# A change to a kernel

A Trainium2 kernel in Tile for eight cores. Each change is traced through the code before it is run; then its result is given, and at the end why.

## The inputs

From the reference program:

~~~python
kernel_name = 'mk_perceiver_d1_seqx_r2_e246e9'
~~~

The reference program's inputs, by name, type and shape, before any split over the cores:

~~~text
x: bfloat16 [8, 64, 512]
ctx_1024: bfloat16 [8, 1601, 512]
L0_xattn_Wq: bfloat16 [512, 512]
L0_xattn_bq: bfloat16 [512]
L0_xattn_Wk: bfloat16 [512, 512]
L0_xattn_bk: bfloat16 [512]
L0_xattn_Wv: bfloat16 [512, 512]
L0_xattn_bv: bfloat16 [512]
L0_xattn_Wo: bfloat16 [512, 512]
L0_xattn_bo: bfloat16 [512]
L0_attn_Wk: bfloat16 [512, 64]
L0_attn_Wv: bfloat16 [512, 64]
L0_attn_Wq: bfloat16 [8, 512, 64]
L0_attn_Wp: bfloat16 [512, 512]
L0_attn_bp: bfloat16 [512]
L0_ffn_rW: bfloat16 [512, 8]
L0_ffn_rb: bfloat16 [8]
L0_ffn_W1: bfloat16 [8, 512, 2048]
L0_ffn_b1: bfloat16 [8, 2048]
L0_ffn_W2: bfloat16 [8, 2048, 512]
L0_ffn_b2: bfloat16 [8, 512]
L0_ffn_sW1: bfloat16 [2, 512, 2048]
L0_ffn_sb1: bfloat16 [2, 2048]
L0_ffn_sW2: bfloat16 [2, 2048, 512]
L0_ffn_sb2: bfloat16 [2, 512]
~~~

## The kernel

This version passes the check below. Parts that the changes do not touch are left out, as marked.

~~~python
import concourse.bass as bass
from concourse import mybir
from concourse.masks import make_identity
F32 = mybir.dt.float32
BF = mybir.dt.bfloat16
ACT = mybir.ActivationFunctionType
ALU = mybir.AluOpType
AX = mybir.AxisListType
CORES = ("core_a", "core_b", "hbm")
PAIR4 = ("core_b", "hbm")
E = 512
NKV = 1601
NT = 13
NEG = -1.0e30
# ... lines 15 to 28 left out
def kv_rows(i):
    return 128 if i < 12 else 65
def kernel(tc, ins, outs):
# ... lines 32 to 36 left out
    with (
        tc.sbuf_pool(name="const", bufs=1) as cp,
        tc.sbuf_pool(name="wts", bufs=1) as wp,
    ):
        ident = cp.tile([128, 128], BF, name="ident")
        make_identity(nc, ident[:])
        ones = cp.tile([1, 128], BF, name="ones")
        nc.gpsimd.memset(ones[:], 1.0)
        eps = cp.tile([64, 1], F32, name="eps")
        nc.gpsimd.memset(eps[:], EPS)
        x_sb = cp.tile([64, E], BF, name="x_sb")
        ctx = wp.tile([128, NT, E], BF, name="ctx")
        body = g["ctx_1024"][0, 0:1536, :].rearrange("(p n) e -> p n e", n=12)
        def load_nat(name, eng):
            t = wp.tile([128, 4, E], BF, name="nat_" + name)
            eng.dma_start(out=t[:], in_=g[name][:, :].rearrange("(o p) e -> p o e", p=128))
            return t
        nc.scalar.dma_start(out=x_sb[:], in_=g["x"][0, :, :])
        wk = load_nat("L0_xattn_Wk", nc.sync)
        nc.scalar.dma_start(out=ctx[:, 0:2, :], in_=body[:, 0:2, :])
        nc.sync.dma_start(out=ctx[:, 2:4, :], in_=body[:, 2:4, :])
        wq = load_nat("L0_xattn_Wq", nc.scalar)
        wv = load_nat("L0_xattn_Wv", nc.sync)
        for a in range(4, 12, 4):
            nc.sync.dma_start(out=ctx[:, a : a + 4, :], in_=body[:, a : a + 4, :])
        nc.sync.dma_start(out=ctx[0:65, 12, :], in_=g["ctx_1024"][0, 1536:NKV, :])
        wo = load_nat("L0_xattn_Wo", nc.sync)
        def bcast(name, ap, n):
            t = cp.tile([n, E], BF, name=name)
            nc.gpsimd.dma_start(out=t[:], in_=ap.partition_broadcast(n))
            return t
        def row(name, ap):
            t = cp.tile([1, E], BF, name=name)
            nc.gpsimd.dma_start(out=t[:], in_=ap)
            return t
        def cols(name, ap, n):
            t = cp.tile([128, n], BF, name=name)
            nc.gpsimd.dma_start(out=t[:], in_=ap.rearrange("(o p) -> p o", p=128))
            f = cp.tile([128, n], F32, name=name + "f")
            nc.gpsimd.tensor_copy(f[:], t[:])
            return f
        bk = cols("bk", g["L0_xattn_bk"][:], 4)
        bq = cols("bq", g["L0_xattn_bq"][:], 4)
        bvr = row("bvr", g["L0_xattn_bv"][:][None, :])
        bvp = cp.tile([1, 2, 2, 4, 32], BF, name="bvp")
        for f in range(2):
            nc.gpsimd.tensor_copy(
                bvp[:, f], bvr[:].rearrange("p (f g e d) -> p f e g d", f=2, g=4, e=2)[:, f]
            )
        bo = row("bo", g["L0_xattn_bo"][:][None, :])
        bp = row("bp", g["L0_attn_bp"][:][None, :])
        b1 = cols("b1", g["L0_ffn_b1"][0, :], 16)
        sb1 = cols("sb1", g["L0_ffn_sb1"][0, :], 4)
        b2 = bcast("b2", g["L0_ffn_b2"][0, :], 128)
        sb2 = row("sb2", g["L0_ffn_sb2"][0, :][None, :])
        rb = cp.tile([128, 8], BF, name="rb")
        nc.gpsimd.dma_start(out=rb[:], in_=g["L0_ffn_rb"][:].partition_broadcast(128))
        awk = wp.tile([128, 4, 64], BF, name="awk")
        nc.sync.dma_start(out=awk[:], in_=g["L0_attn_Wk"][:, :].rearrange("(k p) d -> p k d", p=128))
        awv = wp.tile([128, 4, 64], BF, name="awv")
        nc.sync.dma_start(out=awv[:], in_=g["L0_attn_Wv"][:, :].rearrange("(k p) d -> p k d", p=128))
        awq = wp.tile([128, 4, 8, 64], BF, name="awq")
        for k in range(4):
            nc.sync.dma_start(
                out=awq[:, k, :, :],
                in_=g["L0_attn_Wq"][:, k * 128 : (k + 1) * 128, :].rearrange("h p d -> p h d"),
            )
        awp = wp.tile([128, 4, E], BF, name="awp")
        nc.sync.dma_start(out=awp[:], in_=g["L0_attn_Wp"][:, :].rearrange("(k p) d -> p k d", p=128))
        rw = wp.tile([128, 4, 8], BF, name="rw")
        nc.sync.dma_start(out=rw[:], in_=g["L0_ffn_rW"][:, :].rearrange("(k p) d -> p k d", p=128))
        sw1 = wp.tile([128, 4, E], BF, name="sw1")
        nc.sync.dma_start(out=sw1[:], in_=g["L0_ffn_sW1"][0, :, :].rearrange("(k p) d -> p k d", p=128))
        sw2 = wp.tile([128, 4, E], BF, name="sw2")
        nc.sync.dma_start(out=sw2[:], in_=g["L0_ffn_sW2"][0, :, :].rearrange("(k p) d -> p k d", p=128))
        w1 = wp.tile([128, 4, 2048], BF, name="w1")
        for k in range(4):
            nc.sync.dma_start(out=w1[:, k, :], in_=g["L0_ffn_W1"][0, k * 128 : (k + 1) * 128, :])
        w2 = wp.tile([128, 16, E], BF, name="w2")
        for k in range(0, 16, 4):
            nc.sync.dma_start(
# ... lines 118 to 290 stand in the diff
                    wo[:, :, (c // 2) * 256 : (c // 2) * 256 + 256].rearrange(
# ... lines 292 to 311 stand in the diff
                nc.gpsimd.affine_select(
                    out=mask[64 * h2 : 64 * h2 + 64],
                    in_=mask[64 * h2 : 64 * h2 + 64],
                    compare_op=ALU.is_ge,
                    fill=NEG,
                    base=0,
                    pattern=[[0, 4], [-1, 64]],
                    channel_multiplier=1,
# ... lines 320 to 347 stand in the diff
                    op=ALU.mult,
                )
# ... lines 350 to 389 stand in the diff
                start=True,
# ... lines 391 to 419 stand in the diff
                    bias=nmx[:, a : a + 1],
                    scale=512.0**-0.5,
# ... lines 422 to 461 stand in the diff
            (recv,) = cc.sems
            n = cc.remote_dma_broadcast_einops(every[:], mine[:], remote_sem=recv, repeat="R p k t -> S p R k t")
            cc.wait_inc(recv, n, acquire=[every[:]])
        with (
            tc.sbuf_pool(name="fo", bufs=1) as fp,
            tc.sbuf_pool(name="fa", bufs=1) as xp,
            tc.sbuf_pool(name="fs", bufs=2) as sp,
            tc.psum_pool(name="pf", bufs=3) as pm,
        ):
            part = [fp.tile([128, E], BF, name=f"part{j}") for j in range(4)]
            red = [fp.tile([16, E], BF, name=f"red{j}") for j in range(4)]
            fin = [fp.tile([16, E], BF, name=f"fin{j}") for j in range(4)]
            allf = [fp.tile([16, 8, E], BF, name=f"allf{j}") for j in range(4)]
            sw2h = xp.tile([128, 4, E], BF, name="sw2h")
            nc.gpsimd.tensor_scalar(sw2h[:], sw2[:], 0.5, None, op0=ALU.mult)
            hs = xp.tile([128, 4, 4, 8, 16], BF, name="hs")
            for o in range(4):
                p = pm.tile([128, 512], F32, name="p_h", tag="h")
                for k in range(4):
                    nc.tensor.matmul(
                        p[:].rearrange("p (r t) -> p r t", t=64),
                        sw1[:, k, o * 128 : (o + 1) * 128],
                        every[:, :, k, :],
                        start=k == 0,
                        stop=k == 3,
                    )
                nc.scalar.activation(
                    hs[:, o].rearrange("p j r a -> p r j a"),
                    p[:].rearrange("p (r j a) -> p r j a", j=4, a=16),
                    ACT.Gelu,
                    bias=sb1[:, o : o + 1],
                )
            wts = xp.tile([128, 4], F32, name="wts")
            xc = xp.tile([128, 4, 4, 128], BF, name="xc")
            for j in range(4):
                nc.vector.tensor_copy(
                    xc[:, j].rearrange("p k (r t) -> p r k t", t=16), every[:, :, :, 16 * j : 16 * j + 16]
                )
            pgt = pm.tile([128, 4, 8], F32, name="pgt", tag="g", bufs=1)
            for j in range(4):
                for k in range(4):
                    nc.tensor.matmul(pgt[:, j, :], xc[:, j, k, :], rw[:, k, :], start=k == 0, stop=k == 3)
            gt = xp.tile([128, 4, 8], F32, name="gt")
            nc.vector.tensor_tensor(gt[:], pgt[:], rb[:, None, :].broadcast_to([128, 4, 8]), op=ALU.add)
            m8 = xp.tile([128, 4, 8], F32, name="m8")
            for j in range(4):
                nc.vector.max(m8[:, j, :], gt[:, j, :])
            ge = xp.tile([128, 4], F32, name="ge")
            nc.vector.tensor_copy(ge[:, :, None], gt[:, :, bass.ds(pid, 1)])
            sel = xp.tile([128, 4], F32, name="sel")
            nc.vector.tensor_tensor(sel[:], ge[:], m8[:, :, 1], op=ALU.is_ge)
            msum = xp.tile([128, 4], F32, name="msum")
            nc.vector.tensor_tensor(msum[:], m8[:, :, 0], m8[:, :, 1], op=ALU.add)
            dlt = xp.tile([128, 4], F32, name="dlt")
            nc.vector.scalar_tensor_tensor(dlt[:], ge[:], 2.0, msum[:], op0=ALU.mult, op1=ALU.subtract)
            th = xp.tile([128, 4], F32, name="th")
            nc.scalar.activation(th[:], dlt[:], ACT.Tanh, scale=0.5)
            nc.vector.tensor_scalar(th[:], th[:], 0.5, 0.5, op0=ALU.mult, op1=ALU.add)
            nc.vector.tensor_tensor(wts[:], th[:], sel[:], op=ALU.mult)
            h = xp.tile([128, 16, 4, 8, 16], BF, name="h")
            ysh = xp.tile([128, 4, E], F32, name="ysh")
            def hidden(o):
                p = pm.tile([128, 512], F32, name="p_h2", tag="h")
                for k in range(4):
                    nc.tensor.matmul(
                        p[:].rearrange("p (r t) -> p r t", t=64),
                        w1[:, k, o * 128 : (o + 1) * 128],
                        every[:, :, k, :],
                        start=k == 0,
                        stop=k == 3,
                    )
                nc.scalar.activation(
                    h[:, o].rearrange("p j r a -> p r j a"),
                    p[:].rearrange("p (r j a) -> p r j a", j=4, a=16),
                    ACT.Gelu,
                    bias=b1[:, o : o + 1],
                )
            def shared_out(j):
                p1 = pm.tile([128, 512], F32, name="p_s", tag="s", bufs=1)
                nc.tensor.matmul(p1[:], ones[:], sb2h[:], start=True, stop=False)
# ... lines 542 to 545 left out
                nc.vector.scalar_tensor_tensor(
                    ysh[:, j, :], b2[:], wts[:, j : j + 1], p1[:], op0=ALU.mult, op1=ALU.add
# ... lines 548 to 552 left out
            for j in range(4):
                p2 = pm.tile([128, 512], F32, name="p_y", tag="y", bufs=2)
# ... lines 555 to 558 left out
                nc.vector.scalar_tensor_tensor(
                    part[j][:], p2[:], wts[:, j : j + 1], ysh[:, j, :], op0=ALU.mult, op1=ALU.add
# ... lines 561 to 566 left out
                ) as cc:
                    r1, r2 = cc.sems
                    n = cc.remote_dma_broadcast_einops(
                        red[j][:], part[j][:], remote_sem=r1, reduce="R (S a) f -> S a f", op=ALU.add
                    )
                    cc.wait_inc(r1, n, acquire=[red[j][:]], acquire_for_writing=[part[j][:]])
                    nc.vector.tensor_tensor(fin[j][:], red[j][:], x2r[:, j, :], op=ALU.add)
# ... lines 574 to 581 left out
~~~

## The check

Each version is built for the chip and then run in the instruction-level simulator with its race detector on. The run must end, and the outputs must be finite and agree with the reference within bounds. A version can fail by a data race, a semaphore race, a deadlock, NaN or inf, wrong values, a read of memory that it has not written, or a refusal by the build. The simulator fills memory that was never written with NaN and refuses most reads of bytes that still belong to an earlier tile. Tile gives a tile its slot at its first write; tiles of one tag take their slots in the order in which the code first writes them, while other ready work may be reordered; a deadlock over slots is found when the kernel is built.

## Change 1, to the kernel above

~~~diff
--- before.py
+++ after.py
@@ -118,173 +118,198 @@
                 out=w2[:, k : k + 4, :],
                 in_=g["L0_ffn_W2"][0, k * 128 : (k + 4) * 128, :].rearrange("(k p) d -> p k d", p=128),
             )
-        def layernorm(pool, src, outp, tag):
-            st = pool.tile([64, 6], F32, name="st_" + tag)
-            mv = pool.tile([64, 2], F32, name="mv_" + tag)
-            nc.vector.bn_stats(out=st[:], in_=src)
-            nc.vector.bn_aggr(out=mv[:], in_=st[:])
-            lv = pool.tile([64, 1], F32, name="lv_" + tag)
-            nc.scalar.activation(lv[:], mv[:, 1:2], ACT.Ln, bias=eps[:])
-            rs = pool.tile([64, 1], F32, name="rs_" + tag)
-            nc.scalar.activation(rs[:], lv[:], ACT.Exp, scale=-0.5)
-            nm = pool.tile([64, 1], F32, name="nm_" + tag)
-            nc.vector.scalar_tensor_tensor(nm[:], mv[:, 0:1], -1.0, rs[:], op0=ALU.mult, op1=ALU.mult)
-            nc.vector.tensor_scalar(
-                outp[:, 0:256], src[:, 0:256], mv[:, 0:1], rs[:], op0=ALU.subtract, op1=ALU.mult
-            )
-            nc.scalar.activation(outp[:, 256:512], src[:, 256:512], ACT.Identity, bias=nm[:], scale=rs[:])
         mine = cp.tile([128, 4, 64], BF, name="mine")
         every = cp.tile([128, 8, 4, 64], BF, name="every")
         x2b = cp.tile([64, E], BF, name="x2b")
         x2r = cp.tile([16, 4, E], BF, name="x2r")
+        V, A, T = nc.vector, nc.scalar, nc.tensor
+        def layernorm(pool, src, tag, between=None):
+            st = pool.tile([64, 6], F32, name="st_" + tag)
+            mv = pool.tile([64, 2], F32, name="mv_" + tag)
+            V.bn_stats(out=st[:], in_=src)
+            V.bn_aggr(out=mv[:], in_=st[:])
+            lv = pool.tile([64, 1], F32, name="lv_" + tag)
+            A.activation(lv[:], mv[:, 1:2], ACT.Ln, bias=eps[:])
+            rs = pool.tile([64, 1], F32, name="rs_" + tag)
+            A.activation(rs[:], lv[:], ACT.Exp, scale=-0.5)
+            if between is not None:
+                between()
+            nm = pool.tile([64, 1], F32, name="nm_" + tag)
+            V.scalar_tensor_tensor(nm[:], mv[:, 0:1], -1.0, rs[:], op0=ALU.mult, op1=ALU.mult)
+            ya = pool.tile([64, 256], BF, name="ya_" + tag)
+            yb = pool.tile([64, 256], BF, name="yb_" + tag)
+            A.activation(yb[:], src[:, 256:512], ACT.Identity, bias=nm[:], scale=rs[:])
+            V.tensor_scalar(ya[:], src[:, 0:256], mv[:, 0:1], rs[:], op0=ALU.subtract, op1=ALU.mult)
+            return ya, yb
         with (
             tc.sbuf_pool(name="xa", bufs=1) as xp,
             tc.sbuf_pool(name="xs", bufs=3) as sp,
             tc.psum_pool(name="pmm", bufs=3) as pm,
+            tc.manual_schedule(
+                engines={mybir.EngineType.PE, mybir.EngineType.Activation, mybir.EngineType.DVE}
+            ),
         ):
             def fill(w, m, n):
+                if n == 0:
+                    return
                 junk = pm.tile([128, 512], F32, name="junk", tag="sc")
                 for _ in range(n):
-                    nc.tensor.matmul(
+                    T.matmul(
                         junk[0 : w.shape[1], 0 : m.shape[1]], w, m, start=True, stop=True, skip_group_check=True
                     )
+            def copy(eng, dst, src):
+                if eng is A:
+                    A.copy(dst, src)
+                else:
+                    V.tensor_copy(dst, src)
             zero = xp.tile([128, 512], BF, name="zero")
-            nc.vector.memset(zero[:], 0.0)
-            fill(zero[:, 0:128], zero[:], 7)
-            flip = [0]
-            def evac(dst, src):
-                flip[0] += 1
-                if flip[0] % 2:
-                    nc.vector.tensor_copy(dst, src)
-                else:
-                    nc.scalar.copy(dst, src)
-            def transpose_w(nat, name, perm=False):
-                t = xp.tile([128, 4, E], BF, name="T_" + name, tag="T_wq" if name == "wo" else "T_" + name)
-                for c in range(4):
-                    p = pm.tile([128, E], BF, name="mm_b", tag="mm")
-                    for o in range(4):
-                        if perm:
-                            src = nat[:, o, c].rearrange("p g d -> p (g d)")
-                        else:
-                            src = nat[:, o, c * 128 : (c + 1) * 128]
-                        nc.tensor.transpose(p[:, o * 128 : (o + 1) * 128], src, ident[:])
-                    evac(t[:, c, :], p[:])
-                return t
+            V.memset(zero[:], 0.0)
+            vv = xp.tile([128, NT, 8, 66], BF, name="v")
+            V.memset(vv[:, :, :, 64:66], 1.0)
+            qbd = xp.tile([128, 4, 256], BF, name="qbd")
+            V.memset(qbd[:], 0.0)
+            wT = {
+                n: xp.tile([128, 4, E], BF, name="T_" + n, tag="T_wq" if n == "wo" else "T_" + n)
+                for n in ("wk", "wq", "wv", "wo")
+            }
             ctxT = xp.tile([128, 4, NT * 128], BF, name="ctxT")
             kT = xp.tile([128, 4, NT * 128], BF, name="kT")
-            v = xp.tile([128, NT, 8, 66], BF, name="v")
-            nc.vector.memset(v[:, :, :, 64:66], 1.0)
-            qbd = xp.tile([128, 4, 256], BF, name="qbd")
-            nc.vector.memset(qbd[:], 0.0)
-            def ctx_transpose(i):
+            wop = xp.tile([128, 4, 4, 4, 32], BF, name="wop")
+            def wt_job(nat, name, c, eng, tag="mm"):
+                p = pm.tile([128, E], BF, name="mm_b", tag=tag)
+                for o in range(4):
+                    if name == "wo":
+                        src = nat[:, o, c].rearrange("p g d -> p (g d)")
+                    else:
+                        src = nat[:, o, c * 128 : (c + 1) * 128]
+                    T.transpose(p[:, o * 128 : (o + 1) * 128], src, ident[:])
+                return lambda: copy(eng, wT[name][:, c, :], p[:])
+            def ctx_job(i, eng, tag="mm"):
                 r = kv_rows(i)
-                p = pm.tile([128, 4, 128], BF, name="mm_c", tag="mm")
+                p = pm.tile([128, 4, 128], BF, name="mm_c", tag=tag)
                 for c in range(4):
-                    nc.tensor.transpose(
-                        p[:, c, 0:r], ctx[0:r, i, c * 128 : (c + 1) * 128], ident[0:r, 0:r]
-                    )
-                nc.vector.tensor_copy(ctxT[:, :, i * 128 : i * 128 + r], p[:, :, 0:r])
-            def k_part(c, o):
+                    T.transpose(p[:, c, 0:r], ctx[0:r, i, c * 128 : (c + 1) * 128], ident[0:r, 0:r])
+                return lambda: copy(eng, ctxT[:, :, i * 128 : i * 128 + r], p[:, :, 0:r])
+            def k_job(c, o):
                 lo = c * 512
                 w = min(512, NKV - lo)
                 p = pm.tile([128, 512], F32, name="mm_k", tag="mm")
                 for k in range(4):
-                    nc.tensor.matmul(
+                    T.matmul(
                         p[:, 0:w],
-                        wkT[:, k, o * 128 : (o + 1) * 128],
+                        wT["wk"][:, k, o * 128 : (o + 1) * 128],
                         ctxT[:, k, lo : lo + w],
                         start=k == 0,
                         stop=k == 3,
                     )
-                nc.scalar.activation(kT[:, o, lo : lo + w], p[:, 0:w], ACT.Identity, bias=bk[:, o : o + 1])
-            def v_tile(i):
+                return lambda: A.activation(
+                    kT[:, o, lo : lo + w], p[:, 0:w], ACT.Identity, bias=bk[:, o : o + 1]
+                )
+            def v_job(i):
                 r = kv_rows(i)
                 p = pm.tile([128, 512], F32, name="mm_v", tag="mm")
                 for k in range(4):
-                    nc.tensor.matmul(
+                    T.matmul(
                         p[0:r, :],
                         ctxT[:, k, i * 128 : i * 128 + r],
-                        wvT[:, k, :],
+                        wT["wv"][:, k, :],
                         start=k == 0,
                         stop=k == 3,
                     )
-                src = p[0:r, :].rearrange("p (a d) -> p a d", d=64)
-                nc.vector.tensor_copy(v[0:r, i, :, 0:64], src)
-            wkT = transpose_w(wk, "wk")
-            fill(wk[:, 3, 0:128], wk[:, 3, :], 4)
+                return lambda: V.tensor_copy(
+                    vv[0:r, i, :, 0:64], p[0:r, :].rearrange("p (a d) -> p a d", d=64)
+                )
+            fill(zero[:, 0:128], zero[:], 7)
+            ev = [wt_job(wk, "wk", c, V if c % 2 == 0 else A) for c in range(3)]
+            e3 = wt_job(wk, "wk", 3, A, "sc")
+            def early():
+                ev[0]()
+                ev[1]()
+                ev[2]()
+            xa0, xb0 = layernorm(xp, x_sb[:], "0", early)
+            e3()
+            fill(wk[:, 3, 0:128], wk[:, 3, :], 3)
             for i in range(4):
-                ctx_transpose(i)
-            fill(ctx[:, 3, 0:128], ctx[:, 3, :], 4)
-            xln = xp.tile([64, E], BF, name="xln")
-            layernorm(xp, x_sb[:], xln[:], "0")
-            wqT = transpose_w(wq, "wq")
+                ctx_job(i, V if i % 2 == 0 else A, "sc" if i % 2 else "mm")()
+            for c in range(4):
+                wt_job(wq, "wq", c, V if c % 2 == 0 else A, "sc" if c % 2 else "mm")()
             xT = xp.tile([128, 4, 64], BF, name="xT")
             p = pm.tile([128, 4, 64], BF, name="mm_x", tag="mm")
             for c in range(4):
-                nc.tensor.transpose(p[:, c, :], xln[:, c * 128 : (c + 1) * 128], ident[0:64, 0:64])
-            nc.vector.tensor_copy(xT[:], p[:])
-            p = pm.tile([128, 4, 64], F32, name="mm_q", tag="mm")
+                T.transpose(p[:, c, :], (xa0, xb0)[c // 2][:, (c % 2) * 128 : (c % 2) * 128 + 128], ident[0:64, 0:64])
+            V.tensor_copy(xT[:], p[:])
+            ke = [k_job(0, 0)]
+            pq_ = pm.tile([128, 4, 64], F32, name="mm_q", tag="sc")
             for o in range(4):
                 for k in range(4):
-                    nc.tensor.matmul(
-                        p[:, o, :],
-                        wqT[:, k, o * 128 : (o + 1) * 128],
+                    T.matmul(
+                        pq_[:, o, :],
+                        wT["wq"][:, k, o * 128 : (o + 1) * 128],
                         xT[:, k, :],
                         start=k == 0,
                         stop=k == 3,
                     )
+            ke[0]()
             qb = xp.tile([128, 4, 64], F32, name="qb")
-            nc.vector.tensor_tensor(qb[:], p[:], bq[:, :, None].broadcast_to([128, 4, 64]), op=ALU.add)
+            V.tensor_tensor(qb[:], pq_[:], bq[:, :, None].broadcast_to([128, 4, 64]), op=ALU.add)
             for j in range(4):
-                nc.vector.tensor_scalar(
+                V.tensor_scalar(
                     qbd[32 * j : 32 * j + 32, :, 64 * j : 64 * j + 64],
                     qb[32 * j : 32 * j + 32, :, :],
                     32.0**-0.5,
                     None,
                     op0=ALU.mult,
                 )
-            for o in range(4):
-                k_part(0, o)
+            for o in range(1, 4):
+                k_job(0, o)()
             av = pm.tile([128, 2, 512], F32, name="av", tag="av", bufs=1)
-            def scores(i):
+            U = 2 * NT
+            stiles = {}
+            psc = {}
+            rtiles = {}
+            def sc(u):
+                i, hf = u // 2, u % 2
                 r = kv_rows(i)
-                s = sp.tile([128, 1024], BF, name="s")
-                for hf in range(2):
-                    pp = pm.tile([128, 512], F32, name="sc", tag="sc")
-                    for gg in range(2):
-                        gi = hf * 2 + gg
-                        nc.tensor.matmul(
-                            pp[0:r, gg * 256 : gg * 256 + 256],
-                            kT[:, gi, i * 128 : i * 128 + r],
-                            qbd[:, gi, :],
-                            start=True,
-                            stop=True,
-                        )
-                    t = sp.tile([128, 512], BF, name="t")
-                    if (2 * i + hf) % 5 == 4:
-                        nc.scalar.activation(t[0:r], pp[0:r], ACT.Relu, scale=-1.0)
-                    else:
-                        nc.vector.tensor_scalar(t[0:r], pp[0:r], -1.0, 0.0, op0=ALU.mult, op1=ALU.max)
-                    ln = sp.tile([128, 512], F32, name="ln")
-                    nc.scalar.activation(ln[0:r], t[0:r], ACT.Ln, bias=1.0)
-                    rr = sp.tile([128, 512], BF, name="rr")
-                    nc.scalar.activation(rr[0:r], ln[0:r], ACT.Exp, scale=-1.0)
-                    nc.vector.scalar_tensor_tensor(
-                        s[0:r, hf * 512 : hf * 512 + 512], pp[0:r], 1.0, rr[0:r], op0=ALU.add, op1=ALU.max
-                    )
-                return s
-            def attend(i, s):
+                pp = pm.tile([128, 512], F32, name="sc", tag="sc")
+                for gg in range(2):
+                    gi = hf * 2 + gg
+                    T.matmul(
+                        pp[0:r, gg * 256 : gg * 256 + 256],
+                        kT[:, gi, i * 128 : i * 128 + r],
+                        qbd[:, gi, :],
+                        start=True,
+                        stop=True,
+                    )
+                psc[u] = pp
+            def pre(u):
+                r = kv_rows(u // 2)
+                pp = psc[u]
+                t = sp.tile([128, 512], BF, name="t")
+                if u % 5 == 4:
+                    A.activation(t[0:r], pp[0:r], ACT.Relu, scale=-1.0)
+                else:
+                    V.tensor_scalar(t[0:r], pp[0:r], -1.0, 0.0, op0=ALU.mult, op1=ALU.max)
+                ln = sp.tile([128, 512], F32, name="ln")
+                A.activation(ln[0:r], t[0:r], ACT.Ln, bias=1.0)
+                rr = sp.tile([128, 512], BF, name="rr")
+                A.activation(rr[0:r], ln[0:r], ACT.Exp, scale=-1.0)
+                rtiles[u] = rr
+            def post(u):
+                r = kv_rows(u // 2)
+                s = sp.tile([128, 512], BF, name="s", bufs=14)
+                V.scalar_tensor_tensor(s[0:r], psc[u][0:r], 1.0, rtiles[u][0:r], op0=ALU.add, op1=ALU.max)
+                stiles[u] = s
+            def attend(i):
                 r = kv_rows(i)
                 for a in range(8):
-                    nc.tensor.matmul(
+                    T.matmul(
                         av[:, a // 4, (a % 4) * 65 : (a % 4) * 65 + 65],
-                        s[0:r, a * 128 : a * 128 + 128],
-                        v[0:r, i, a, 0:65],
+                        stiles[2 * i + a // 4][0:r, (a % 4) * 128 : (a % 4) * 128 + 128],
+                        vv[0:r, i, a, 0:65],
                         start=(i == 0 and a % 4 == 0),
                         stop=(i == NT - 1 and a % 4 == 3),
                         skip_group_check=True,
                     )
-            wop = xp.tile([128, 4, 4, 4, 32], BF, name="wop")
             for c in range(4):
                 nc.gpsimd.tensor_copy(
                     wop[:, :, c],
@@ -292,20 +317,6 @@
                         "p o (g b d) -> p o g b d", g=4, b=2
                     )[:, :, :, c % 2, :],
                 )
-            LA = 8
-            for i in range(NT):
-                s = scores(i)
-                if i == 0:
-                    wvT = transpose_w(wv, "wv")
-                    for n in range(4, 8):
-                        ctx_transpose(n)
-                if i + LA < NT:
-                    ctx_transpose(i + LA)
-                if i < 12:
-                    k_part(i // 4 + 1, i % 4)
-                v_tile(i)
-                attend(i, s)
-                s_last = s
             mask = cp.tile([128, 4, 64], BF, name="mask")
             nc.gpsimd.memset(mask[:], 0.0)
             for h2 in range(2):
@@ -320,28 +331,89 @@
                 )
             sb2h = cp.tile([1, E], BF, name="sb2h")
             nc.gpsimd.tensor_scalar(sb2h[:], sb2[:], 0.125, None, op0=ALU.mult)
-            woT = transpose_w(wop, "wo", perm=True)
+            bvb = xp.tile([128, 4, 64], BF, name="bvb")
+            def bv_job():
+                p = pm.tile([128, 4, 64], F32, name="mm_bv", tag="mm")
+                bvf = bvp[:].rearrange("p f e g d -> p (f e g d)")
+                for c in range(4):
+                    T.matmul(p[:, c, :], bvf[:, c * 128 : c * 128 + 128], ones[:, 0:64], start=True, stop=True)
+                return lambda: V.tensor_copy(bvb[:], p[:])
+            jobs = [(0.24, lambda c=c: wt_job(wv, "wv", c, V if c % 2 == 0 else A)) for c in range(4)]
+            def add_ctx(*idx):
+                for i in idx:
+                    jobs.append((0.27, lambda i=i: ctx_job(i, V)))
+            def add_k(c, *os):
+                for o in os:
+                    jobs.append((1.05 if c < 3 else 0.15, lambda c=c, o=o: k_job(c, o)))
+            def add_v(*idx):
+                for i in idx:
+                    jobs.append((1.05, lambda i=i: v_job(i)))
+                    jobs.append((0.54, i))
+            add_ctx(4, 5, 6, 7)
+            add_k(1, 0, 1, 2, 3)
+            add_v(0)
+            add_ctx(8, 9)
+            add_v(1)
+            add_ctx(10, 11)
+            add_k(2, 0)
+            add_v(2)
+            add_k(2, 1, 2, 3)
+            add_v(3)
+            add_ctx(12)
+            add_k(3, 0, 1, 2, 3)
+            add_v(4, 5, 6, 7, 8)
+            for c in range(4):
+                jobs.append((0.24, lambda c=c: wt_job(wop, "wo", c, V if c % 2 == 0 else A)))
+            jobs.append((0.15, bv_job))
+            add_v(9, 10, 11, 12)
+            STEP = sum(j[0] for j in jobs) / (U - 0.5)
+            pend = []
+            done = 0.0
+            sc(0)
+            sc(1)
+            pre(0)
+            for u in range(U):
+                old, pend = pend, []
+                for e in old:
+                    e()
+                if u + 2 < U:
+                    sc(u + 2)
+                if u + 1 < U:
+                    pre(u + 1)
+                post(u)
+                while jobs and (done < (u + 1) * STEP or u == U - 1):
+                    cost, f = jobs.pop(0)
+                    done += cost
+                    if isinstance(f, int):
+                        for e in pend:
+                            e()
+                        pend = []
+                        while 2 * f + 1 not in stiles:
+                            raise AssertionError("order")
+                        attend(f)
+                    else:
+                        if cost > 0.5 or cost == 0.15 or len(pend) == 2:
+                            for e in pend:
+                                e()
+                            pend = []
+                        pend.append(f())
+            for e in pend:
+                e()
+            woT = wT["wo"]
             xacc = pm.tile([64, E], F32, name="xacc", tag="mm")
-            nc.tensor.matmul(xacc[:], ident[0:64, 0:64], x_sb[:], start=True, stop=False, skip_group_check=True)
-            nc.tensor.matmul(xacc[:], ones[:, 0:64], bo[:], start=False, stop=False, skip_group_check=True)
-            bvb = xp.tile([128, 4, 64], BF, name="bvb")
-            p = pm.tile([128, 4, 64], F32, name="mm_bv", tag="mm")
-            bvf = bvp[:].rearrange("p f e g d -> p (f e g d)")
-            for c in range(4):
-                nc.tensor.matmul(p[:, c, :], bvf[:, c * 128 : c * 128 + 128], ones[:, 0:64], start=True, stop=True)
-            nc.vector.tensor_copy(bvb[:], p[:])
-            for c in range(4):
-                nc.tensor.matmul(
-                    xacc[:], bvb[:, c, :], woT[:, c, :], start=False, stop=False, skip_group_check=True
-                )
+            def acc(w, m):
+                T.matmul(xacc[:], w, m, start=False, stop=False, skip_group_check=True)
+            T.matmul(xacc[:], ident[0:64, 0:64], x_sb[:], start=True, stop=False, skip_group_check=True)
+            acc(ones[:, 0:64], bo[:])
+            for c in range(3):
+                acc(bvb[:, c, :], woT[:, c, :])
             avv = av[:, :, 0:260].rearrange("p b (a d) -> p b a d", d=65)
-            fill(s_last[0:65, 0:128], s_last[0:65, 0:512], 8)
             rden = xp.tile([128, 2, 4], F32, name="rden")
-            nc.vector.reciprocal(rden[:], avv[:, :, :, 64])
+            V.reciprocal(rden[:], avv[:, :, :, 64])
             cn = xp.tile([128, 2, 4, 32], BF, name="cn")
             for h2 in range(2):
                 sl = slice(64 * h2, 64 * h2 + 64)
-                nc.vector.tensor_tensor(
+                V.tensor_tensor(
                     cn[sl],
                     avv[sl, :, :, 32 * h2 : 32 * h2 + 32],
                     rden[sl, :, :, None].broadcast_to([64, 2, 4, 32]),
@@ -350,40 +422,22 @@
             cT = xp.tile([128, 2, 128], BF, name="cT")
             p = pm.tile([128, 2, 128], BF, name="mm_ct", tag="mm")
             for hf in range(2):
-                nc.tensor.transpose(p[:, hf, :], cn[:, hf, :, :].rearrange("p a d -> p (a d)"), ident[:])
-            nc.vector.tensor_copy(cT[:], p[:])
-            fill(cn[:, 0].rearrange("p a d -> p (a d)"), woT[:, 0, :], 2)
+                T.transpose(p[:, hf, :], cn[:, hf, :, :].rearrange("p a d -> p (a d)"), ident[:])
+            V.tensor_copy(cT[:], p[:])
+            acc(bvb[:, 3, :], woT[:, 3, :])
             for c in range(4):
-                nc.tensor.matmul(
-                    xacc[:],
-                    cT[:, c // 2, (c % 2) * 64 : (c % 2) * 64 + 64],
-                    woT[:, c, :],
-                    start=False,
-                    stop=False,
-                    skip_group_check=True,
-                )
-            fill(cT[:, 1, :], woT[:, 0, :], 10)
-            yln = xp.tile([64, E], BF, name="yln")
-            layernorm(xp, xacc[:], yln[:], "1")
+                acc(cT[:, c // 2, (c % 2) * 64 : (c % 2) * 64 + 64], woT[:, c, :])
+            fill(cT[:, 1, :], woT[:, 0, :], 6)
+            ya, yb = layernorm(xp, xacc[:], "1")
             yT = xp.tile([128, 4, 64], BF, name="yT")
             p = pm.tile([128, 4, 64], BF, name="p_yt", tag="sc")
             for c in range(4):
-                nc.tensor.transpose(p[:, c, :], yln[:, c * 128 : (c + 1) * 128], ident[0:64, 0:64])
-            nc.vector.tensor_copy(yT[:], p[:])
-            fill(yln[:, 0:128], yln[:], 2)
-            pq = [pm.tile([64, 4, 64], F32, name=f"pq{i}", tag="sc") for i in range(2)]
+                T.transpose(p[:, c, :], (ya, yb)[c // 2][:, (c % 2) * 128 : (c % 2) * 128 + 128], ident[0:64, 0:64])
+            V.tensor_copy(yT[:], p[:])
             pk = pm.tile([64, 2, 64], F32, name="pk", tag="mm")
-            for k in range(4):
-                nc.tensor.matmul(pk[:, 0, :], awk[:, k, :], yT[:, k, :], start=k == 0, stop=k == 3)
-            for k in range(4):
-                nc.tensor.matmul(pk[:, 1, :], yT[:, k, :], awv[:, k, :], start=k == 0, stop=k == 3)
-            for h in range(8):
-                for k in range(4):
-                    nc.tensor.matmul(
-                        pq[h // 4][:, h % 4, :], awq[:, k, h, :], yT[:, k, :], start=k == 0, stop=k == 3
-                    )
+            pq = [pm.tile([64, 4, 64], F32, name=f"pq{i}", tag=("mm", "sc")[i]) for i in range(2)]
             pS = pm.tile([128, 4, 64], F32, name="pS", tag="sc")
-            nc.tensor.matmul(
+            T.matmul(
                 pS[:].rearrange("p a d -> p (a d)"),
                 ident[:],
                 mask[:].rearrange("p a d -> p (a d)"),
@@ -391,29 +445,40 @@
                 stop=False,
                 skip_group_check=True,
             )
+            for k in range(4):
+                T.matmul(pk[:, 0, :], awk[:, k, :], yT[:, k, :], start=k == 0, stop=k == 3)
+            for k in range(4):
+                T.matmul(pk[:, 1, :], yT[:, k, :], awv[:, k, :], start=k == 0, stop=k == 3)
+            for h in range(8):
+                for k in range(4):
+                    T.matmul(
+                        pq[h // 4][:, h % 4, :], awq[:, k, h, :], yT[:, k, :], start=k == 0, stop=k == 3
+                    )
             kv_sb = xp.tile([64, 2, 64], BF, name="kv_sb")
-            nc.scalar.copy(kv_sb[:], pk[:])
-            q_sb = xp.tile([64, 8, 64], BF, name="q_sb")
-            nc.vector.tensor_copy(q_sb[:, 0:4, :], pq[0][:])
-            nc.scalar.copy(q_sb[:, 4:8, :], pq[1][:])
+            A.copy(kv_sb[:], pk[:])
+            q0 = xp.tile([64, 4, 64], BF, name="q0")
+            q1 = xp.tile([64, 4, 64], BF, name="q1")
+            V.tensor_copy(q0[:], pq[0][:])
+            A.copy(q1[:], pq[1][:])
             for a in range(4):
-                nc.tensor.matmul(
+                T.matmul(
                     pS[:, a, :],
-                    q_sb[:, 2 * a : 2 * a + 2, :].rearrange("p a d -> p (a d)"),
+                    (q0, q1)[a // 2][:, (a % 2) * 2 : (a % 2) * 2 + 2, :].rearrange("p a d -> p (a d)"),
                     kv_sb[:, 0, :],
                     start=False,
                     stop=True,
                     skip_group_check=True,
                 )
-            fill(q_sb[:, 6:8, :].rearrange("p a d -> p (a d)"), awp[0:64, 0, :], 12)
+            T.matmul(xacc[:], ones[:, 0:64], bp[:], start=False, stop=False, skip_group_check=True)
+            fill(q1[:, 2:4, :].rearrange("p a d -> p (a d)"), awp[0:64, 0, :], 6)
             mx = xp.tile([128, 4], F32, name="mx")
-            nc.vector.tensor_reduce(mx[:], pS[:], axis=AX.X, op=ALU.max)
+            V.tensor_reduce(mx[:], pS[:], axis=AX.X, op=ALU.max)
             nmx = xp.tile([128, 4], F32, name="nmx")
-            nc.vector.tensor_scalar(nmx[:], mx[:], -(512.0**-0.5), None, op0=ALU.mult)
+            V.tensor_scalar(nmx[:], mx[:], -(512.0**-0.5), None, op0=ALU.mult)
             ex = xp.tile([128, 4, 64], F32, name="ex")
             sme = xp.tile([128, 4], F32, name="sme")
             for a in range(4):
-                nc.scalar.activation(
+                A.activation(
                     ex[:, a, :],
                     pS[:, a, :],
                     ACT.Exp,
@@ -422,40 +487,38 @@
                     accum_out=sme[:, a : a + 1],
                 )
             rse = xp.tile([128, 4], F32, name="rse")
-            nc.vector.reciprocal(rse[:], sme[:])
+            V.reciprocal(rse[:], sme[:])
             pb = xp.tile([128, 4, 64], BF, name="pb")
-            nc.vector.tensor_tensor(pb[:], ex[:], rse[:, :, None].broadcast_to([128, 4, 64]), op=ALU.mult)
+            V.tensor_tensor(pb[:], ex[:], rse[:, :, None].broadcast_to([128, 4, 64]), op=ALU.mult)
             pT = pm.tile([64, 4, 128], BF, name="pT", tag="sc")
             for a in range(4):
-                nc.tensor.transpose(pT[:, a, :], pb[:, a, :], ident[:])
+                T.transpose(pT[:, a, :], pb[:, a, :], ident[:])
             pT_sb = xp.tile([64, 4, 2, 64], BF, name="pT_sb")
-            nc.vector.tensor_copy(pT_sb[:].rearrange("p a b d -> p (a b d)"), pT[:].rearrange("p a d -> p (a d)"))
-            fill(pb[:, 2:4, :].rearrange("p a d -> p (a d)"), awp[:, 0, :], 2)
+            V.tensor_copy(pT_sb[:].rearrange("p a b d -> p (a b d)"), pT[:].rearrange("p a d -> p (a d)"))
+            fill(pb[:, 2:4, :].rearrange("p a d -> p (a d)"), awp[:, 0, :], 1)
             po = pm.tile([128, 4, 64], F32, name="po", tag="mm")
             for h2 in range(2):
-                nc.tensor.matmul(
+                T.matmul(
                     po[64 * h2 : 64 * h2 + 64, :, :],
                     kv_sb[:, 1, :],
                     pT_sb[:, :, h2, :],
                     start=True,
                     stop=True,
                 )
-            nc.tensor.matmul(xacc[:], ones[:, 0:64], bp[:], start=False, stop=False, skip_group_check=True)
             o_sb = xp.tile([128, 4, 64], BF, name="o_sb")
-            nc.vector.tensor_copy(o_sb[:], po[:])
+            V.tensor_copy(o_sb[:], po[:])
             for a in range(4):
-                nc.tensor.matmul(
+                T.matmul(
                     xacc[:], o_sb[:, a, :], awp[:, a, :], start=False, stop=a == 3, skip_group_check=True
                 )
-            fill(o_sb[:, 2:4, :].rearrange("p a d -> p (a d)"), awp[:, 0, :], 11)
-            zln = xp.tile([64, E], BF, name="zln")
-            layernorm(xp, xacc[:], zln[:], "2")
+            fill(o_sb[:, 2:4, :].rearrange("p a d -> p (a d)"), awp[:, 0, :], 6)
+            za, zb = layernorm(xp, xacc[:], "2")
             p = pm.tile([128, 4, 64], BF, name="p_zt", tag="mm")
             for c in range(4):
-                nc.tensor.transpose(p[:, c, :], zln[:, c * 128 : (c + 1) * 128], ident[0:64, 0:64])
-            nc.vector.tensor_copy(mine[:], p[:])
-            fill(zln[:, 384:512], zln[:], 14)
-            nc.scalar.copy(x2b[:], xacc[:])
+                T.transpose(p[:, c, :], (za, zb)[c // 2][:, (c % 2) * 128 : (c % 2) * 128 + 128], ident[0:64, 0:64])
+            V.tensor_copy(mine[:], p[:])
+            fill(zb[:, 0:128], awp[0:64, 0, :], 8)
+            A.copy(x2b[:], xacc[:])
             for j in range(4):
                 nc.sync.dma_start(out=x2r[:, j, :], in_=x2b[16 * j : 16 * j + 16, :])
         with tc.collective(replica_groups=[list(range(8))], shared_outs=[every[:]], sems=1) as cc:
~~~

### Trace

1. The hunks in order.
 - `layernorm` moves and now returns two [64,256] tiles, `ya` and `yb`. It takes a `between` callback.
 - `tc.manual_schedule` fixes the code's order on PE, Activation and DVE.
 - The transposes, k and v projections become jobs returning their evacuation as a lambda. Some take PSUM tag "sc".
 - `wT` makes four tiles at once; "wo" shares "T_wq".
 - Scores split into `sc`/`pre`/`post` per half tile. `s` becomes [128,512] with `bufs=14`.
 - A cost-driven job list replaces the `LA` loop.
 - `bvb` moves into a job. The `xacc` order changes, and the `bp` matmul moves earlier.
 - `pq[0]` goes to "mm". `q_sb` becomes `q0`, `q1`. Fill counts change.

2. Space. PSUM: "sc" 3 banks, "mm" 3, and `av` at [128,2,512] fp32 is 4 KiB, 2 banks: 8, the count the Trainium skill gives per partition. SBUF: `s` goes from 3 × 2 KiB to 14 × 1 KiB, +8 KiB. The LN and `q` tiles keep their bytes. A rough sum of wts 78, const about 19, xa about 70 and xs 26 KiB is near 193 KiB, well under the roughly 208 KiB usable that the Trainium skill states for SBUF. Omitted lines 32 to 36 cannot be added, but they open before these pools.

3. Opening slots. `fill(...,7)` takes one "sc" tile without readers. `ev` holds three "mm" tiles and `e3` one "sc". Could `ctx_job(0)` need an "mm" slot whose reader comes later? `early` emits `ev[0]()` to `ev[2]()` inside `layernorm`, and `e3()` follows, all before it. Each later opening job is evacuated at once, except `ke[0]`, held over `pq_` ("sc"). No shortage arises.

4. Job clock. Costs: wv 0.96, nine ctx 2.43, k1 and k2 8.4, k3 0.6, thirteen v/attend 20.67, wo 0.96, bv 0.15; total 34.17. `STEP` = 34.17/25.5 = 1.34.
 - u=0: wv0–3, ctx4, ctx5 (1.50).
 - u=1: ctx6, ctx7, k1,0 (3.09). u=2: k1,1. u=3: k1,2 and k1,3 (6.24).
 - u=4: v0. u=5: attend 0, ctx8. u=6: ctx9, v1. u=7: attend 1, ctx10, ctx11, k2,0 (11.55).
 - u=8: v2. u=9: attend 2, k2,1. u=10: k2,2. u=11: k2,3 (16.29). u=12: v3, attend 3.
 - u=13: ctx12, k3 ×4 (18.75, under 18.76), v4.

5. Does a score read `kT` before it is written? `sc(8)` (i=4, columns 512 on) is issued at u=6. Chunk 1 ended at u=3, and its last evacuation is flushed by `for e in old` at u=4. `sc(16)` at u=14 needs chunk 2, issued by u=11 and flushed by u=12. `sc(24)` at u=22 needs chunk 3, issued at u=13. All writes precede the reads in code order.

6. Do projections read `ctxT` or `wT["wv"]` still pending? Every k job costs 1.05 or 0.15 and every v job 1.05, so `if cost > 0.5 or cost == 0.15 or len(pend) == 2` flushes first. k3,0 flushes ctx12; k2,0 flushes ctx11; k1,0 flushes ctx7. The wv copies end with the u=1 flush, ahead of v0 at u=4.

7. Attend order, continued. u=14: attend 4. u=15: v5, attend 5. u=16: v6. u=17: attend 6, v7. u=18: attend 7, v8. u=19: attend 8, wo0. u=20: wo1–3, bv, v9. u=21: attend 9, v10. u=22: attend 10. u=23: v11, attend 11. u=24: v12. u=25: attend 12. Attend f needs `stiles[2f+1]`. The tightest are f=11 at u=23 (needs 23) and f=12 at u=25 (needs 25). `post(u)` stands before the job loop, so the AssertionError does not fire. Pending v copies are flushed in the integer branch before `attend(f)`.

8. Can the 14 `s` slots block DVE? `post(14)` needs s0 free: attend 0 came at u=5. `post(20)` needs attend 3 (u=12), `post(22)` attend 4 (u=14), `post(25)` attend 5 (u=15). Every release comes earlier in code order. `rr`, `t` and `ln` with 3 slots reuse after `post(u-3)` or the earlier Ln/Exp.

9. "sc" in the loop: at `sc(u+2)`, tiles u, u+1 and u+2 live, exactly three; tile u−1 ended at `post(u-1)`. "mm": at most two pending plus none unflushed, since a third short job flushes first. Any code-order run fits the slots, so fixed orders on three engines do not close a cycle.

10. Tail "mm": `xacc` stays live to `A.copy(x2b[:], xacc[:])`. `mm_ct` ends with the `cT` copy. Then `pk` and `pq[0]` fill slots two and three. `po` comes after `A.copy(kv_sb...)` and `V.tensor_copy(q0...)`. Would rotation demand `xacc`'s slot? Slots come from a free pool, so a held slot is skipped.

11. Tail "sc": `pS` is written before `pq[1]` although requested after it. The slot comes at first write, and `p_yt` is already copied. `pS`, `pq[1]` and junk make three; `pT` follows `A.copy(q1...)`.

12. Values. `s` half a//4, column (a%4)*128, matches the old [128,1024] layout. `start=(i == 0 and a % 4 == 0)` opens each `av` bank once and attends run in order 0 to 12. `xacc` gets x, bo, four bvb and four cT terms before LN1; `bp` follows LN1 and precedes LN2. `bvb` is written by u=20. `bvb[:, 3]` is accumulated before the LN1 read. pS opens with the mask and adds with `start=False`; the pk and pq groups between them lie in other banks, so its written bits stand.

13. Sharing of "T_wq": wo's first write is at u=19, wq's last read is the `pq_` matmuls before the loop. The slot arrives at first write, so `woT` does not overwrite `wqT` early.

14. PSUM collisions: DVE and ACT both read `xacc` in `layernorm`, and Relu shares a score bank with `post`. Both are accesses to one tile, and same-bank pairs of two engines within a tensor are serialised. Operands: fills use K=64 for both `q1`/`zb` and `awp[0:64]`. bf16 PSUM is only read by ACT and DVE, which the Trainium skill allows.

15. Names: `sb2h`, `mask`, `x2r`, `mine`, `every` all remain defined in const; the removed `evac`, `flip` and `s_last` have no printed later use. Lambdas bind `c=c`, `i=i`, `o=o`; `p` is local per job.

16. Weighing: no fault was found. The riskiest new access is `sc(u + 2)` reading `kT` filled by a cost-paced job; the `for e in old` flush and the counts of step 5 close it. What remains is manual scheduling's unseen checks. The forecast is that the version passes.

Verdict before the run: it passes the check (chance of passing: 84 in 100).

### Result

The version passed the check.

## Why change 1 passed

A near version read memory that it had not written, or went out of bounds:

~~~text
concourse.bass_interp.WorkerFailure: Worker process crashed during simulation: 1 (exit code 1), 2 (exit code 1), 3 (exit code 1), 4 (exit code 1), 5 (exit code 1), 6 (exit code 1), 7 (exit code 1), 8 (exit code 1)
Worker 1 raised RuntimeError: Attempt to read data for sbuf tensor ctxT_211 (id: 50) accessed memory that's partially uninitialized
(The other workers' errors are in this exception's `raised`, and on stderr.)
~~~

From that version to this one:

~~~diff
--- before.py
+++ after.py
@@ -374,4 +374,7 @@
             pre(0)
             for u in range(U):
+                old, pend = pend, []
+                for e in old:
+                    e()
                 if u + 2 < U:
                     sc(u + 2)
@@ -379,7 +382,4 @@
                     pre(u + 1)
                 post(u)
-                old, pend = pend, []
-                for e in old:
-                    e()
                 while jobs and (done < (u + 1) * STEP or u == U - 1):
                     cost, f = jobs.pop(0)
@@ -393,6 +393,8 @@
                         attend(f)
                     else:
-                        if len(pend) == 2:
-                            pend.pop(0)()
+                        if cost > 0.5 or cost == 0.15 or len(pend) == 2:
+                            for e in pend:
+                                e()
+                            pend = []
                         pend.append(f())
             for e in pend:
~~~

The weak spot is a job reading `ctxT` while its copy still waits in `pend` as an uncalled lambda. By the code's own order, that read would then come before the write.

At u=1, ctx6 and ctx7 leave `pend` holding two copies, and `k_job(1, 0)` comes next. It reads `ctxT[:, k, lo : lo + w]`, columns 512 to 1023, which include tile 7 (896 to 1023). Its cost is 1.05, so `if cost > 0.5 or cost == 0.15 or len(pend) == 2` empties the whole list before `f()` issues the matmuls.

The near version had `if len(pend) == 2: pend.pop(0)()`. That ran only ctx6's copy and left ctx7's pending, so the matmuls read unwritten columns. The message names `ctxT` as "partially uninitialized". It does not name the reader; `k_job(1, 0)` is likely, being the first such read in code order. The same old line would leave ctx11 pending before k2,0, and ctx12 (one entry, nothing popped) before k3,0.

The moved `for e in old` flush stood ahead of the job loop in both versions, so it does not explain this message. The deciding rule, a write must be issued before its read, comes from the code and the message.

On a chip. No chip run of this version is shown, and a pass in the simulator leaves that open.

The trace in hindsight. The forecast was right. Step 6 decided it: k jobs flush all of `pend`, named for ctx7, ctx11 and ctx12.

Step 6, "The wv copies end with the u=1 flush", is false: wv2 flushes wv0 and wv1, and ctx4 flushes wv2 and wv3, all at u=0; the u=1 flush takes ctx4 and ctx5.

Step 13, "wo's first write is at u=19", is false: at u=19 wo0 only transposes into PSUM; its copy into `T_wq` runs in the `for e in old` flush at u=20.

Neither alters the finding. The job totals, 34.17 and 1.34, and the u-by-u order recount correctly. Step 16 singled out `kT`, whereas the near fault was in `ctxT`. Step 2 left lines 32 to 36 uncounted; the pass settles that doubt and step 16's about manual scheduling, for the build and simulator.

To carry over. When evacuations are deferred as lambdas and engines follow code order, list which copies are still pending at each job that reads their destination, and check that the flush condition empties all of them, not just the oldest.
